# A change to a kernel

A Trainium2 kernel in raw Bass. Each change is traced through the code before it is run; then its result is given, and at the end why.

## The inputs

From the reference program:

~~~python
kernel_name = 'mk_early_fusion_embed_d1_tok_img768_r4_80bb74'
~~~

The reference program's inputs, by name, type and shape:

~~~text
x: float32 [32, 3, 96, 96]
x_txt: int32 [32, 32]
L0_tok_W: float32 [192, 3840]
L0_tok_b: float32 [192]
L0_tok_gamma: float32 [192]
L0_tok_beta: float32 [192]
L0_txt_weight: float32 [50257, 192]
L0_attn_qkv_w: float32 [576, 192]
L0_attn_qkv_b: float32 [576]
L0_attn_proj_w: float32 [192, 192]
L0_attn_proj_b: float32 [192]
L0_ffn_f_know: float32 [128, 192, 128]
L0_ffn_r_know: float32 [128, 128, 192]
L0_ffn_W_fk: float32 [192, 64]
L0_ffn_b_fk: float32 [64]
L0_ffn_W_rk: float32 [192, 64]
L0_ffn_b_rk: float32 [64]
L0_ffn_emb_fk: float32 [128, 64]
L0_ffn_emb_rk: float32 [128, 64]
~~~

## The kernel

This version passes the check below. Parts that the changes do not touch are left out, as marked.

~~~python
from contextlib import ExitStack
import numpy as np
import concourse.bass as bass
from concourse import mybir
F32 = mybir.dt.float32
BF16 = mybir.dt.bfloat16
I32 = mybir.dt.int32
U32 = mybir.dt.uint32
U16 = mybir.dt.uint16
ALU = mybir.AluOpType
ACT = mybir.ActivationFunctionType
AX = mybir.AxisListType
BATCH, CHANNELS, IMAGE, PATCH = 32, 3, 96, 16
D = 192
HALF = D // 2
# ... lines 16 to 19 left out
S = NPATCH + NTEXT
T = BATCH * S
# ... lines 22 to 30 left out
MARK = 3.0e38
# ... lines 32 to 59 stand in the diff
    with ctx:
        def sb(name, shape, dt=F32):
            return ctx.enter_context(nc.sbuf_tensor(name, shape, dt))
        sem = {}
        def S_(name):
            sem[name] = ctx.enter_context(nc.semaphore(name))
        def dram(name, shape, dt=F32):
# ... lines 67 to 74 stand in the diff
        ones_f = sb("ones_f", [P, P])
        upper_b = sb("upper_b", [P, P], BF16)
        ones_b = sb("ones_b", [P, P], BF16)
        upper_f = sb("upper_f", [P, P])
        upper_in = sb("upper_in", [P, P])
# ... lines 80 to 84 left out
        iota_e = sb("iota_e", [P, NE])
        iota_t = sb("iota_t", [P, max(SPILLS)])
        head_mask = sb("head_mask", [HALF, HH])
        early = sb("early", [P, 38 * D])
        wa = early[:, 0:16 * D].rearrange("p (s d) -> p s d", d=D)
        wl = early[:, 16 * D:24 * D].rearrange("p (s d) -> p s d", d=D)
# ... lines 91 to 110 stand in the diff
        tokT = sb("tokT", [HALF, 2, 4 * NPATCH])
# ... lines 112 to 134 left out
        srec = sb("srec", [S, HEADS])
# ... lines 136 to 142 stand in the diff
        t_q = sb("t_q", [P, P])
        t_e = sb("t_e", [P, 2, 2, NE])
# ... lines 145 to 151 stand in the diff
        idx = sb("idx", [P, NT, 2, 8], U32)
# ... lines 153 to 174 stand in the diff
        s_f = sb("s_f", [P, K4])
        s_i = sb("s_i", [P, 4, K4], I32)
        t_h = sb("t_h", [P, DEPTH, D])
# ... lines 178 to 189 stand in the diff
        turn_bank = [bank[0], bank[1], bank[6], bank[7]]
        ps_pred = bank[0:2]
        ps_true = bank[2:4]
        ps_front, ps_vp, ps_pt, ps_eo = bank[4], bank[5], bank[6], bank[7]
        for name in (
# ... lines 195 to 202 left out
            *[f"t_in{d}" for d in range(DEPTH)], "t_stat", "t_aggr", "t_eps", "t_rstd", "t_shift", "t_norm", "t_turn", "t_xt", "t_qmm",
# ... lines 204 to 214 stand in the diff
        block = ctx.enter_context(nc.Block())
        def own16(b, par):
            return b * 8 + (16 - 8 * par)
        def slots_of(eng, slot):
# ... lines 219 to 229 left out
        def is_static(b):
            return isinstance(b, int)
        def runs(b, lo, hi):
            return not is_static(b) or lo <= b <= hi
        def route_in_turn(step):
            for i in range(-3, NT):
                step(i)
        def part_of(i):
# ... lines 238 to 255 stand in the diff
            return j * (each // DEPTH) + (each - each // DEPTH * d)
        class Steps:
            def __init__(self, eng, name, per_tile):
                self.eng, self.sem, self.per, self.at, self.base = eng, sem[name], per_tile, per_tile, 0
            def start(self, i):
                assert self.at == self.per, self.at
                self.base, self.at = i * self.per, 0
            def done(self, ins):
                ins.then_inc(self.sem, 1)
                self.at += 1
            def wait(self):
                self.eng.wait_ge(self.sem, self.base + self.at)
# ... lines 268 to 271 left out
        def _(sp):
# ... lines 273 to 318 left out
            sp.wait_ge(sem["zeroed"], 2)
# ... lines 320 to 326 stand in the diff
                if runs(b, 0, BATCH - 1):
                    load_residual(b, par)
# ... lines 329 to 337 stand in the diff
                    load_images(quad(b, m, 2))
# ... lines 339 to 354 left out
            for i in range(DEPTH):
# ... lines 356 to 385 stand in the diff
                    sp.wait_ge(sem["summed2"], i - 1)
                sp.dma_start(t_h[:, i % 2, :], h1[i * P:(i + 1) * P, :]).then_inc(sem[f"res_in{i % 2}"], 16)
            def store_out(i):
                sp.wait_ge(sem["summed2"], i + 1)
                sp.dma_start(out_rows[i * P:(i + 1) * P, :], g_sum[:, i % DEPTH, :]).then_inc(sem[f"out_done{i % DEPTH}"], 16)
                if i + 2 < NT:
                    load_res(i + 2)
            def load_sums(g, n):
# ... lines 394 to 397 left out
                rows = slots_g[g][n * GROUP * P:(n + 1) * GROUP * P, :]
# ... lines 399 to 404 stand in the diff
                    sp.wait_ge(sem[f"spread{d}"], 16 * K4 * in_turn(d, end))
# ... lines 406 to 419 left out
        def _(pool):
# ... lines 421 to 525 left out
            def t_rstd(i):
# ... lines 527 to 530 left out
                nc.gpsimd.tensor_tensor(mv2[:, 1:2], mv2[:, 1:2], eps_col[:], ALU.add).then_inc(sem["t_eps"], 1)
# ... lines 532 to 534 left out
                nc.gpsimd.tensor_scalar(mv2[:, 3:4], mv2[:, 0:1], mv2[:, 2:3], -1.0, ALU.mult, ALU.mult).then_inc(sem["t_shift"], 1)
            def t_one_hot(i):
                if i >= 2:
                    pool.wait_ge(sem["t_pos"], i - 1)
# ... lines 539 to 547 stand in the diff
                nc.gpsimd.tensor_scalar(t_hot[:, i % 3], t_e[:, i % 2], MARK / 2, None, ALU.is_ge).then_inc(sem["t_hot"], 1)
# ... lines 549 to 554 left out
# ... lines 555 to 566 stand in the diff
                for k in range(K4):
                    nc.gpsimd.indirect_dma_start(g_in[:, i % DEPTH, k, 0:width], None, src,
                                                 bass.IndirectOffsetOnAxis(s_all[:, r - 1, i, k:k + 1], 0)).then_inc(sem[f"got{i % DEPTH}"], 16)
            def spread_sums(i):
                pool.wait_ge(sem["summed1"], i + 1)
# ... lines 572 to 597 stand in the diff
                for i in range(first, end):
                    fetch(2, i, slots_y[part_of(i)], D)
        @block.scalar
        def _(act):
            def copy_xt(b, par):
# ... lines 603 to 605 left out
                nc.scalar.activation(xnT[:, par], ps_front[0:HALF, 0:2 * S].rearrange("p (c s) -> p c s", c=2),
                                     ACT.Copy).then_inc(sem["xt_copied"], 1)
# ... lines 608 to 699 left out
            def t_query(i):
# ... lines 701 to 703 left out
                nc.scalar.activation(t_q[:], bank[1][:, 0:P], ACT.Identity, bias=rt_b[:, 0:1]).then_inc(sem["t_qd"], 1)
            def t_exped(i):
# ... lines 706 to 711 left out
# ... lines 712 to 718 stand in the diff
                if i + 3 < NT:
                    t_norm(i + 3)
                if i >= 0:
                    t_placed(i)
# ... lines 723 to 726 left out
# ... lines 727 to 748 stand in the diff
                d = j % DEPTH
                if j >= DEPTH:
                    act.wait_ge(sem[f"m_out{d}"], 16 * (in_turn(d, GROUPS) + j // DEPTH))
                for t in range(GROUP):
                    act.wait_ge(sem["m_mm1"], j * GROUP + t + 1)
                    nc.scalar.activation(m_y[:, d, t, :], bank[2 + t][:, 0:D], ACT.Copy).then_inc(sem["m_done1"], 1)
                act.wait_ge(sem["m_done1"], (j + 1) * GROUP)
                act.dma_start(slots_y[g][(j - FIRST_GROUP[g]) * GROUP * P:(j - FIRST_GROUP[g] + 1) * GROUP * P, :].rearrange("(p t) d -> p t d", p=P),
                              m_y[:, d]).then_inc(sem[f"m_out{d}"], 16)
# ... lines 758 to 761 left out
        def _(pe):
# ... lines 763 to 920 left out
            def t_logits(i):
# ... lines 922 to 925 left out
                nc.tensor.matmul(logits_of(i).rearrange("p r n -> p (r n)"), t_q[:], emb_t[:], start=True, stop=True).then_inc(sem["t_logit"], 1)
            def t_position(i):
                at = bank[3 + i % 2][:, 0:2 * NE]
                if i < NT:
                    pe.wait_ge(sem["t_hot"], i + 1)
# ... lines 931 to 937 stand in the diff
                if i < NT:
                    last = nc.tensor.matmul(at, upper_b[:], t_hot[:, i % 3].rearrange("p r n -> p (r n)"), start=(i == 0), stop=True)
# ... lines 940 to 951 left out
# ... lines 952 to 998 stand in the diff
                    pe.wait_ge(sem[f"h_in{d}"], 16 * (j // DEPTH + 1))
                if j >= 1:
                    pe.wait_ge(sem["m_xt1"], (j - 1) * GROUP + t + 1)
                nc.tensor.transpose(turn_bank[t][:, 0:P], m_h[:, d, t, :], ident[:]).then_inc(sem["m_turn1"], 1)
            def multiply_second(j, t, matrices, spill):
                pe.wait_ge(sem["m_xt1"], j * GROUP + t + 1)
                if j >= 1:
# ... lines 1006 to 1014 stand in the diff
                for t in range(0, GROUP, AHEAD):
                    for ahead in range(t + AHEAD, t + 2 * AHEAD):
                        if ahead < GROUP:
                            turn_second(j, ahead)
                        elif j + 1 < stop:
# ... lines 1020 to 1026 stand in the diff
                for jj in range(PART_GROUPS[g]):
# ... lines 1028 to 1038 stand in the diff
            def plain():
                dve.sem_inc(sem["dve_steps"], 1)
# ... lines 1041 to 1072 left out
            def take8(b, par, r):
                base = 16 * b + 4 * r
# ... lines 1075 to 1198 left out
                    dve.wait_ge(sem["t_hot"], i - 1)
# ... lines 1200 to 1202 left out
            def t_step(i):
# ... lines 1204 to 1209 left out
                if 0 <= i + 1 < NT:
# ... lines 1211 to 1243 stand in the diff
            steps.wait()
            nc.vector.sem_inc(sem["tiles_known"], 1)
# ... lines 1246 to 1256 stand in the diff
                                                          ALU.is_equal, ALU.mult, accum_out=s_f[:, k:k + 1])
                st.done(last)
                st.wait()
                st.done(nc.vector.scalar_tensor_tensor(s_i[:, 0], idf[:, i, r], float(size), s_f[:], ALU.mult, ALU.add))
                st.wait()
# ... lines 1262 to 1264 left out
                st.wait()
# ... lines 1266 to 1272 left out
            nc.vector.tensor_reduce(e_sum[:], e_all[:], AX.X, ALU.add).then_inc(sem["t_weights"], 1)
            dve.wait_ge(sem["t_exped"], NT)
            dve.wait_ge(sem["t_weights"], 3)
            nc.vector.scalar_tensor_tensor(z_all[:], z_all[:], 1e-8, e_sum[:], ALU.mult, ALU.add).then_inc(sem["t_weights"], 1)
            dve.wait_ge(sem["t_weights"], 4)
            nc.vector.reciprocal(e_sum[:], z_all[:]).then_inc(sem["t_weights"], 1)
# ... lines 1279 to 1303 stand in the diff
                d = i % DEPTH
                st.start(i)
                dve.wait_ge(sem[f"got{d}"], 16 * K4 * (i // DEPTH + 1 + (in_turn(d) if r == 2 else 0)))
                if i >= DEPTH:
                    dve.wait_ge(sem[f"spread{d}"], 16 * K4 * (i // DEPTH)) if r == 1 else dve.wait_ge(sem[f"out_done{d}"], 16 * (i // DEPTH))
                elif r == 2:
                    dve.wait_ge(sem[f"spread{d}"], 16 * K4 * in_turn(d))
                for k in range(K4):
# ... lines 1312 to 1316 left out
                    ins = nc.vector.scalar_tensor_tensor(g_sum[:, d, 0:width], g_in[:, d, k, 0:width], w,
# ... lines 1318 to 1322 left out
                if r == 2:
                    st.wait()
                    dve.wait_ge(sem[f"res_in{i % 2}"], 16 * (i // 2 + 1))
                    nc.vector.tensor_tensor(g_sum[:, d, :], g_sum[:, d, :], t_h[:, i % 2, :], ALU.add).then_inc(sem["summed2"], 1)
# ... lines 1327 to 1346 stand in the diff
        "w_qkv", "qk_bias", "row_vec", "w_proj", "f_know", "r_know", "w_route", "route_bias", "emb"]
def lay_out(x, x_txt, L0_tok_W, L0_tok_b, L0_tok_gamma, L0_tok_beta, L0_txt_weight, L0_attn_qkv_w,
# ... lines 1349 to 1365 left out
    rows = lambda *v: np.broadcast_to(np.stack(v)[None], (P, len(v), D))
# ... lines 1367 to 1393 left out
~~~

## The check

Each version is built for the chip and then run in the instruction-level simulator with its race detector on. The run must end, and the outputs must be finite and agree with the reference within bounds. A version can fail by a data race, a semaphore race, a deadlock, NaN or inf, wrong values, a read of memory that it has not written, or a refusal by the build. The simulator fills memory that was never written with NaN and refuses most reads of bytes that still belong to an earlier tile. The race detector takes semaphore waits and drains, with what follows from them, as order. Queue order serves between TensorE's matmuls and transposes, except in the row-tile case below; on another engine it does not order a compute instruction's write after an earlier compute instruction's read, whatever the distance. It also counts as data races, when nothing orders them, two engines on one PSUM bank and 32-partition quadrant, reads included; two matmuls from different row tiles of one tiling mode into one bank and quadrant; and two Pool instructions in which different Q7 cores both read or both write the same 16 partitions, the cores being counted from each operand's start partition. A wait on an engine's compute instruction covers its earlier compute instructions. Most reads of SBUF or PSUM bytes last written under another tensor's name are refused, padding included.

## Change 1, to the kernel above

~~~diff
--- before.py
+++ after.py
@@ -32,28 +32,26 @@
 NE, R, DS, K4 = 128, 128, 64, 4
 P = 128
 NT = T // P
-SPILL = T * K4 // P
-TILES = SPILL + NE
-SLOTS = TILES * P
 HALVED = P // 2
-PARTS = ((0, 7), (7, NT))
-SPILLS = (SPILL,) + tuple((end - first) * P * K4 // HALVED for first, end in PARTS)
-SPILL_AT = (0, SPILLS[0], SPILLS[0] + SPILLS[1])
-PART_ROWS = ((NE + SPILLS[1]) * HALVED, (NE + SPILLS[2]) * HALVED)
+PARTS = ((0, 9), (9, NT))
+SPILLS = tuple((end - first) * P * K4 // HALVED for first, end in PARTS for r in range(2))
+SPILL_AT = tuple(sum(SPILLS[:q]) for q in range(4))
+PART_ROWS = tuple((NE + SPILLS[2 * g]) * HALVED for g in range(2))
 PT = HEADS * (HD + 1)
 FIRST, LAST = 4, 24
 N_ZERO = 28
-ZERO_W = TILES * D // N_ZERO
+ZERO_X = tuple(-(-n // (P * 7)) * 7 * D // N_ZERO for n in PART_ROWS)
 ZERO_G = tuple(-(-n // (P * 7)) * 7 * R // N_ZERO for n in PART_ROWS)
 GROUP = 4
-GROUPS = TILES // GROUP
-MAIN = NE // GROUP
-PART_GROUPS = (PART_ROWS[0] // (GROUP * P), PART_ROWS[1] // (GROUP * P))
+PART_GROUPS = tuple(n // (GROUP * P) for n in PART_ROWS)
 PART_MAIN = NE * HALVED // (GROUP * P)
 FIRST_GROUP = (0, PART_GROUPS[0])
+GROUPS = sum(PART_GROUPS)
 DEPTH = 4
 AHEAD = 2
-R_CHUNK = 8
+CHUNK = 8
+CHUNKS = NE // CHUNK
+LATE = 13
 def build(nc, a_x, l_x, text_ids, w_shift_a, w_shift_l, w_mid_a, w_mid_l, tok_vec, tok_bias, vocab,
           w_qkv, qk_bias, row_vec, w_proj, f_know, r_know, w_route, route_bias, emb, out):
     ctx = ExitStack()
@@ -67,8 +65,8 @@
             return nc.dram_tensor(name, shape, dt, kind="Internal").ap()
         h0 = dram("h0", [T, D])
         h1 = dram("h1", [T, D])
-        slots_x = dram("slots_x", [SLOTS, D])
-        slots_h = dram("slots_h", [SLOTS, R])
+        slots_x = [dram(f"slots_x{g}", [ZERO_X[g] * N_ZERO * P // D, D]) for g in range(2)]
+        slots_h = [dram(f"slots_h{g}", [PART_ROWS[g], R]) for g in range(2)]
         slots_g = [dram(f"slots_g{g}", [ZERO_G[g] * N_ZERO * P // R, R]) for g in range(2)]
         slots_y = [dram(f"slots_y{g}", [PART_ROWS[g], D]) for g in range(2)]
         ident = sb("ident", [P, P])
@@ -91,20 +89,24 @@
         wma = early[:, 24 * D:28 * D].rearrange("p (s d) -> p s d", d=D)
         wml = early[:, 28 * D:30 * D].rearrange("p (s d) -> p s d", d=D)
         text = early[:, 30 * D:38 * D].rearrange("p (s d) -> p s d", d=D)
-        m_w = early[:, 0:DEPTH * GROUP * 2 * P].rearrange("p (g t f) -> p g t f", g=DEPTH, t=GROUP)
-        m_x = early[:, DEPTH * GROUP * 2 * P:DEPTH * GROUP * (2 * P + D)].rearrange("p (g t f) -> p g t f", g=DEPTH, t=GROUP)
+        m_x = early[:, 0:DEPTH * GROUP * D].rearrange("p (g t f) -> p g t f", g=DEPTH, t=GROUP)
+        m_h = early[:, 0:DEPTH * GROUP * R].rearrange("p (g t f) -> p g t f", g=DEPTH, t=GROUP)
+        xn_from = DEPTH * GROUP * D
+        xn_all = early[:, xn_from:xn_from + NT * D].rearrange("p (i d) -> p i d", d=D)
+        g_in = early[:, xn_from:xn_from + DEPTH * K4 * D].rearrange("p (g k d) -> p g k d", g=DEPTH, k=K4)
+        g_sum = early[:, xn_from + NT * D:xn_from + (NT + DEPTH) * D].rearrange("p (g d) -> p g d", d=D)
+        w_rt = sb("w_rt", [HALF, 2, P])
+        rt_b = sb("rt_b", [P, 1])
+        emb_t = sb("emb_t", [P, 2 * NE])
+        shared_from = (nc.sbuf_base + 31) // 32 * 32
         tok_row = sb("tok_row", [P, 2, D])
         tok_b = sb("tok_b", [HALF, 2])
         qkv = sb("qkv", [HALF, 2, 3 * D])
         qk_b = sb("qk_b", [HALF, 4])
         row_b = sb("row_b", [P, 2, D])
         wp = sb("wp", [HALF, 2, D])
-        w_rt = sb("w_rt", [HALF, 2, P])
-        rt_b = sb("rt_b", [P, 1])
         emb_n = sb("emb_n", [P, 2, DS])
-        emb_t = sb("emb_t", [P, 2 * NE])
-        shared_from = nc.sbuf_base
-        zero = sb("zero", [P, ZERO_W])
+        zero = sb("zero", [P, max(ZERO_X)])
         ids = sb("ids", [P, 8], I32)
         xa = sb("xa", [P, 4, HALO, HALO])
         xl = sb("xl", [P, 4, HALO, HALO // 2])
@@ -136,7 +138,11 @@
         pT = sb("pT", [S, 2, HH * S])
         oT = sb("oT", [HALF, 2, S])
         h1b = sb("h1b", [S, 2, D])
-        xn_all = sb("xn_all", [P, NT, D])
+        emb_s = sb("emb_s", [P, 2, DS])
+        emb_m = sb("emb_m", [P, 8])
+        late_from = shared_from + LATE * CHUNK * 2 * R * 4
+        assert nc.sbuf_base <= late_from
+        sb("pad", [P, (late_from - nc.sbuf_base) // 4])
         t_stat = sb("t_stat", [P, 2, 8])
         t_mv = sb("t_mv", [P, 2, 4])
         t_xT = sb("t_xT", [HALF, 2, P])
@@ -145,7 +151,7 @@
         t_junk = sb("t_junk", [P, 2, 2, NE])
         t_hot = sb("t_hot", [P, 3, 2, NE], BF16)
         t_seen = sb("t_seen", [P, 2, 2, NE], BF16)
-        seen_before = sb("seen_before", [P, NE], BF16)
+        seen_before = sb("seen_before", [P, 2, NE], BF16)
         top = sb("top", [P, NT, 2, 8])
         t_four = sb("t_four", [P, 2, 2, 8])
         t_nm = sb("t_nm", [P, NT, 2])
@@ -153,22 +159,20 @@
         e_all = sb("e_all", [P, NT, 2, K4])
         e_sum = sb("e_sum", [P, NT, 2])
         z_all = sb("z_all", [P, NT, 2])
-        count = sb("count", [P, 3, NE])
-        emb_s = sb("emb_s", [P, 2, DS])
-        emb_m = sb("emb_m", [P, 8])
-        ntile_i = sb("ntile_i", [P, 6], I32)
-        ntile = sb("ntile", [P, 3])
-        ntile_b = sb("ntile_b", [P, 3, NE])
-        ends = sb("ends", [P, 3])
+        count = sb("count", [P, 4, NE])
+        ntile_i = sb("ntile_i", [P, 2, 4], I32)
+        ntile = sb("ntile", [P, 4])
+        ntile_b = sb("ntile_b", [P, 4, NE])
+        ends = sb("ends", [P, 4])
         ended = sb("ended", [P, sum(SPILLS)])
-        shared_from = (shared_from + 31) // 32 * 32
-        pad = NE * D * 4 - (nc.sbuf_base - shared_from)
-        if pad > 0:
-            sb("pad", [P, pad // 4 + 8])
+        shared_size = NE * 2 * R * 4
+        assert nc.sbuf_base <= shared_from + shared_size, (nc.sbuf_base, shared_from + shared_size)
+        sb("rest", [P, (shared_from + shared_size - nc.sbuf_base) // 4 + 8])
+        f_all = nc.alloc_sbuf_tensor_at("f_all", [P, NE, 2 * R], F32, offset=shared_from)
         r_all = nc.alloc_sbuf_tensor_at("r_all", [P, NE, D], F32, offset=shared_from)
-        place = sb("place", [P, NT, 2, NE])
+        place = sb("place", [P, 2, NT, NE])
         idf = sb("idf", [P, NT, 2, K4])
-        base = sb("base", [P, 3, NE])
+        base = sb("base", [P, 4, NE])
         s_at = sb("s_at", [P, NE])
         s_over = sb("s_over", [P, NE])
         s_hit = sb("s_hit", [P, K4, NE])
@@ -178,12 +182,8 @@
         weights = sb("weights", [P, NT, 2, K4])
         tile_e = sb("tile_e", [P, sum(SPILLS)], I32)
         s_all = sb("s_all", [P, 2, NT, K4], I32)
-        g_in = m_x
-        g_sum = sb("g_sum", [P, DEPTH, D])
-        m_xT = sb("m_xT", [P, GROUP, 2 * P])
-        m_quarters = m_xT[:].rearrange("p t (q s) -> p t q s", q=4)
-        m_halves = m_quarters[:, :, 0:4:3, :]
-        m_h = sb("m_h", [P, DEPTH, GROUP, R])
+        m_xT = place[:, 0].rearrange("p i n -> p (i n)")[:, 0:GROUP * 8 * HALVED].rearrange("p (t c s) -> p t c s", t=GROUP, c=2)
+        m_halves = m_xT.rearrange("p t c (q s) -> p t c q s", q=4)[:, :, :, 0:4:3, :]
         m_y = sb("m_y", [P, DEPTH, GROUP, D])
         m_yh = m_y[:].rearrange("p g t f -> p (g t f)")[:, 0:DEPTH * GROUP * R].rearrange("p (g t f) -> p g t f", g=DEPTH, t=GROUP)
         bank = [ctx.enter_context(nc.psum_tensor(f"bank{i}", [P, 512], F32)) for i in range(8)]
@@ -204,11 +204,11 @@
             "t_qd", "t_logit", "t_peak", "t_index", "t_marked", "t_exped", "t_hot", "t_seen", "t_pos", "t_placed",
             "t_weights", "fresh", "base_steps",
             "base_products", "tiles_known",
-            "halves_cleared", "slot_steps0", "slot_steps1", "slots_known0", "slots_known1", "sent0", "sent1",
+            "weights_known", "halves_cleared", "f_in0", "f_in1", "slot_steps0", "slot_steps1", "slots_known0", "slots_known1", "sent0", "sent1",
             *[f"got{d}" for d in range(DEPTH)], "sum_steps1", "sum_steps2", "summed1", "summed2",
             *[f"spread{d}" for d in range(DEPTH)], "r_in",
             "res_in0", "res_in1", *[f"out_done{d}" for d in range(DEPTH)], "pool_steps",
-            *[f"{n}{d}" for d in range(DEPTH) for n in ("m_in", "h_in", "m_out", "m_over", "m_w")],
+            *[f"{n}{d}" for d in range(DEPTH) for n in ("m_in", "h_in", "m_out")],
             *[f"{n}{r}" for r in range(2) for n in ("m_turn", "m_xt", "m_mm", "m_done")],
         ):
             S_(name)
@@ -238,18 +238,15 @@
             return 0 if i < PARTS[0][1] else 1
         def own(i, par, each):
             return i * (each // 2) + (each - each // 2 * par)
-        def groups_of(eng, body):
-            for j in range(DEPTH):
-                body(j, j % DEPTH, False)
-            with eng.Fori(DEPTH, MAIN - 2 * DEPTH + 1, DEPTH) as j:
-                for d in range(DEPTH):
-                    body(j + d, d, False)
-            for j in range(MAIN - DEPTH, MAIN + DEPTH):
-                body(j, j % DEPTH, j >= MAIN)
-            with eng.Fori(MAIN + DEPTH, GROUPS - DEPTH, DEPTH) as j:
-                for d in range(DEPTH):
-                    body(j + d, d, True)
-            body(GROUPS - 1, (GROUPS - 1) % DEPTH, True)
+        def first_order(g):
+            main = list(range(PART_MAIN))
+            spill = list(range(PART_MAIN, PART_GROUPS[g]))
+            return main + spill if g == 0 else spill + main
+        def matrix_numbers(eng, q, jj):
+            at = SPILL_AT[q] + (jj - PART_MAIN) * 2 * GROUP
+            return nc.values_load_multi_w_load_instructions(
+                tile_e[0:1, at:at + 2 * GROUP], engines=[eng], min_val=0, max_val=NE - 1,
+                skip_runtime_bounds_check_because="tile_e is a count of matrices, cut off at NE - 1")[1]
         def in_turn(d, n=NT):
             return len(range(d, n, DEPTH))
         def own_d(j, d, each):
@@ -320,7 +317,7 @@
             def store_h1(b, par):
                 sp.wait_ge(sem["h1_done"], b + 1)
                 sp.dma_start(h1[bass.ds(b * S, S), :], h1b[:, par, :]).then_inc(sem[f"h1_out{par}"], 16)
-            slots_flat = slots_x.rearrange("(p s) d -> p (s d)", p=P)
+            slots_x_flat = [rows.rearrange("(p s) d -> p (s d)", p=P) for rows in slots_x]
             slots_g_flat = [rows.rearrange("(p s) d -> p (s d)", p=P) for rows in slots_g]
             def slot(b, m):
                 par = m % 2
@@ -329,9 +326,8 @@
                 if par == 0 and runs(b, 0, BATCH - 4):
                     load_h0(b + 3, 1)
                 if runs(b, 2, BATCH - 3):
-                    sp.dma_start(slots_flat[:, bass.ds((b - 2) * ZERO_W, ZERO_W)], zero[:]).then_inc(sem["slots_zeroed"], 16)
-                    for g, width in enumerate(ZERO_G):
-                        sp.dma_start(slots_g_flat[g][:, bass.ds((b - 2) * width, width)], zero[:, 0:width]).then_inc(sem["slots_zeroed"], 16)
+                    for rows, width in zip(slots_x_flat + slots_g_flat, ZERO_X + ZERO_G):
+                        sp.dma_start(rows[:, bass.ds((b - 2) * width, width)], zero[:, 0:width]).then_inc(sem["slots_zeroed"], 16)
                 if runs(b, 3, BATCH + 1):
                     store_h1(b - 3, 1 - par)
                 if m == 0 and runs(b, 0, BATCH - 12):
@@ -356,30 +352,41 @@
                 load_h1(i)
             for par in range(2):
                 sp.wait_ge(sem[f"h1_out{par}"], 16 * (BATCH // 2))
+            def load_f(c):
+                sp.dma_start(f_all[0:HALF, c * CHUNK:(c + 1) * CHUNK, :],
+                             f_know[:, c * CHUNK:(c + 1) * CHUNK, :]).then_inc(sem["f_in0" if c < LATE else "f_in1"], 16)
+            sp.wait_ge(sem["slots_zeroed"], 4 * 16 * N_ZERO)
             for i in range(DEPTH, NT):
                 load_h1(i)
-            def load_spill(matrices, rows, j, d):
-                numbers = nc.values_load_multi_w_load_instructions(
-                    tile_e[0:1, bass.ds((j - MAIN) * GROUP, GROUP)], engines=[mybir.EngineType.SP], min_val=0, max_val=NE - 1,
-                    skip_runtime_bounds_check_because="tile_e is a count of matrices, cut off at NE - 1")[1]
-                for t, e in enumerate(numbers):
-                    sp.dma_start(m_w[0:rows, d, t:t + 1, 0:matrices.shape[2]],
-                                 matrices[:, bass.ds(e, 1), :]).then_inc(sem[f"m_over{d}"], 16)
-            def load_first(j, d, spill):
-                if not is_static(j) or j >= DEPTH:
-                    sp.wait_ge(sem["m_mm0"], (j - DEPTH + 1) * GROUP)
-                if spill:
-                    load_spill(f_know, HALF, j, d)
-                else:
-                    sp.dma_start(m_w[0:HALF, d, :, :], f_know[:, bass.ds(j * GROUP, GROUP), :]).then_inc(sem[f"m_w{d}"], 16)
+                load_f(i - DEPTH)
+            sp.wait_ge(sem["weights_known"], 1)
             sp.wait_ge(sem["tiles_known"], 1)
-            groups_of(sp, load_first)
-            sp.wait_ge(sem["slots_known0"], NT)
-            sp.wait_ge(sem["sent0"], 16 * K4 * 9)
-            sp.wait_ge(sem["sent1"], 16 * K4 * 8)
-            sp.wait_ge(sem["m_mm0"], TILES)
-            for e in range(0, NE, R_CHUNK):
-                sp.dma_start(r_all[:, e:e + R_CHUNK, :], r_know[:, e:e + R_CHUNK, :]).then_inc(sem["r_in"], 16)
+            for c in range(LATE, CHUNKS):
+                load_f(c)
+            def load_rows(g, n):
+                j = FIRST_GROUP[g] + n
+                d = j % DEPTH
+                if j >= DEPTH:
+                    sp.wait_ge(sem["m_turn0"], (j - DEPTH + 1) * GROUP)
+                at = first_order(g)[n] * GROUP * P
+                sp.dma_start(m_x[:, d], slots_x[g][at:at + GROUP * P, :].rearrange("(p t) d -> p t d", p=P)).then_inc(sem[f"m_in{d}"], 16)
+            def load_r(c):
+                last_use = -(-(c + 1) * CHUNK * D // (CHUNK * 2 * R)) - 1
+                sp.wait_ge(sem["m_mm0"], (FIRST_GROUP[1] + PART_GROUPS[1] - PART_MAIN + last_use + 1) * GROUP)
+                sp.dma_start(r_all[:, c * CHUNK:(c + 1) * CHUNK, :], r_know[:, c * CHUNK:(c + 1) * CHUNK, :]).then_inc(sem["r_in"], 16)
+            for g, (first, end) in enumerate(PARTS):
+                sp.wait_ge(sem[f"sent{g}"], 16 * K4 * (end - first))
+                for n in range(DEPTH):
+                    load_rows(g, n)
+                chunk = 0
+                for n in range(PART_GROUPS[g]):
+                    if n + DEPTH < PART_GROUPS[g]:
+                        load_rows(g, n + DEPTH)
+                    while g == 1 and chunk < CHUNKS and n > PART_GROUPS[1] - PART_MAIN + -(-(chunk + 1) * CHUNK * D // (CHUNK * 2 * R)) - 1:
+                        load_r(chunk)
+                        chunk += 1
+            for c in range(chunk, CHUNKS):
+                load_r(c)
             out_rows = out.rearrange("b s d -> (b s) d")
             def load_res(i):
                 if i >= 2:
@@ -399,6 +406,7 @@
                 sp.dma_start(m_h[:, d], rows.rearrange("(p t) d -> p t d", p=P)).then_inc(sem[f"h_in{d}"], 16)
             load_res(0)
             load_res(1)
+            sp.wait_ge(sem["m_turn0"], GROUPS * GROUP)
             for g, (first, end) in enumerate(PARTS):
                 sp.wait_ge(sem["summed1"], end)
                 for d in range(DEPTH):
@@ -539,9 +547,8 @@
                 if i >= 1:
                     pool.wait_ge(sem["t_hot"], i)
                     if i == PARTS[1][0]:
-                        nc.gpsimd.tensor_tensor(seen_before[:], t_seen[:, (i - 1) % 2, 1], t_hot[:, (i - 1) % 3, 1], ALU.add)
-                        nc.gpsimd.memset(t_seen[:, i % 2, 1], 0.0)
-                        nc.gpsimd.tensor_tensor(t_seen[:, i % 2, 0], t_seen[:, (i - 1) % 2, 0], t_hot[:, (i - 1) % 3, 0], ALU.add).then_inc(sem["t_seen"], 1)
+                        nc.gpsimd.tensor_tensor(seen_before[:], t_seen[:, (i - 1) % 2], t_hot[:, (i - 1) % 3], ALU.add)
+                        nc.gpsimd.memset(t_seen[:, i % 2], 0.0).then_inc(sem["t_seen"], 1)
                     else:
                         nc.gpsimd.tensor_tensor(t_seen[:, i % 2], t_seen[:, (i - 1) % 2], t_hot[:, (i - 1) % 3], ALU.add).then_inc(sem["t_seen"], 1)
                 pool.wait_ge(sem["t_marked"], i + 1)
@@ -555,12 +562,12 @@
             pool.wait_ge(sem["t_hot"], NT)
             pool.wait_ge(sem["t_pos"], NT - 1)
             nc.gpsimd.tensor_tensor(t_seen[:, NT % 2], t_seen[:, (NT - 1) % 2], t_hot[:, (NT - 1) % 3], ALU.add).then_inc(sem["t_seen"], 1)
-            pool.wait_ge(sem["slots_zeroed"], 3 * 16 * N_ZERO)
+            pool.wait_ge(sem["slots_zeroed"], 4 * 16 * N_ZERO)
             for i in range(NT):
                 pool.wait_ge(sem["slots_known0"], i + 1)
                 for k in range(K4):
-                    nc.gpsimd.indirect_dma_start(slots_x, bass.IndirectOffsetOnAxis(s_all[:, 0, i, k:k + 1], 0),
-                                                 xn_all[:, i, :], None).then_inc(sem[f"sent{i % 2}"], 16)
+                    nc.gpsimd.indirect_dma_start(slots_x[part_of(i)], bass.IndirectOffsetOnAxis(s_all[:, 0, i, k:k + 1], 0),
+                                                 xn_all[:, i, :], None).then_inc(sem[f"sent{part_of(i)}"], 16)
             def fetch(r, i, src, width):
                 if i >= DEPTH:
                     pool.wait_ge(sem[f"summed{r}"], i - DEPTH + 1)
@@ -572,26 +579,16 @@
                 for k in range(K4):
                     nc.gpsimd.indirect_dma_start(slots_g[part_of(i)], bass.IndirectOffsetOnAxis(s_all[:, 1, i, k:k + 1], 0),
                                                  g_sum[:, i % DEPTH, 0:R], None).then_inc(sem[f"spread{i % DEPTH}"], 16)
-            def load_rows(j, d):
-                if not is_static(j) or j >= DEPTH:
-                    pool.wait_ge(sem["m_turn0"], (j - DEPTH + 1) * GROUP)
-                nc.gpsimd.dma_start(m_x[:, d], slots_x[bass.ds(j * (GROUP * P), GROUP * P), :].rearrange(
-                    "(p t) d -> p t d", p=P)).then_inc(sem[f"m_in{d}"], 16)
-            pool.wait_ge(sem["sent0"], 16 * K4 * 9)
-            pool.wait_ge(sem["sent1"], 16 * K4 * 8)
-            for d in range(DEPTH):
-                load_rows(d, d)
-            with pool.Fori(DEPTH, GROUPS - DEPTH, DEPTH) as j:
+            for g, (first, end) in enumerate(PARTS):
+                pool.wait_ge(sem[f"sent{g}"], 16 * K4 * (end - first))
+            for g, (first, end) in enumerate(PARTS):
                 for d in range(DEPTH):
-                    load_rows(j + d, d)
-            load_rows(GROUPS - 1, (GROUPS - 1) % DEPTH)
-            for d in range(DEPTH):
-                pool.wait_ge(sem[f"m_out{d}"], 16 * in_turn(d, GROUPS))
-            for i in range(NT):
-                fetch(1, i, slots_h, R)
-                if i >= 1:
-                    spread_sums(i - 1)
-            spread_sums(NT - 1)
+                    pool.wait_ge(sem[f"m_out{d}"], 16 * in_turn(d, FIRST_GROUP[g] + PART_GROUPS[g]))
+                for i in range(first, end):
+                    fetch(1, i, slots_h[g], R)
+                    if i > first:
+                        spread_sums(i - 1)
+                spread_sums(end - 1)
             for g, (first, end) in enumerate(PARTS):
                 for d in range(DEPTH):
                     pool.wait_ge(sem[f"m_out{d}"], 16 * (in_turn(d, GROUPS) + in_turn(d, FIRST_GROUP[g] + PART_GROUPS[g])))
@@ -712,7 +709,7 @@
                 last.then_inc(sem["t_exped"], 1)
             def t_placed(i):
                 act.wait_ge(sem["t_pos"], i + 1)
-                nc.scalar.activation(place[:, i], bank[3 + i % 2][:, 0:2 * NE].rearrange("p (r n) -> p r n", r=2), ACT.Copy).then_inc(sem["t_placed"], 1)
+                nc.scalar.activation(place[:, :, i], bank[3 + i % 2][:, 0:2 * NE].rearrange("p (r n) -> p r n", r=2), ACT.Copy).then_inc(sem["t_placed"], 1)
             def t_step(i):
                 if 0 <= i + 2 < NT:
                     t_turned(i + 2)
@@ -727,22 +724,20 @@
             route_in_turn(t_step)
             act.wait_ge(sem["t_weights"], 1)
             nc.scalar.activation(e_all[:], e_all[:], ACT.Exp).then_inc(sem["t_weights"], 1)
-            def keep_first(j, d):
-                if not is_static(j) or j >= DEPTH:
-                    act.wait_ge(sem[f"m_out{d}"], own_d(j - DEPTH, d, 16))
+            def keep_first(g, n):
+                j = FIRST_GROUP[g] + n
+                d = j % DEPTH
+                if j >= DEPTH:
+                    act.wait_ge(sem[f"m_out{d}"], 16 * (j // DEPTH))
                 for t in range(GROUP):
                     act.wait_ge(sem["m_mm0"], j * GROUP + t + 1)
                     nc.scalar.activation(m_yh[:, d, t, :], bank[2 + t][:, 0:R], ACT.Copy).then_inc(sem["m_done0"], 1)
                 act.wait_ge(sem["m_done0"], (j + 1) * GROUP)
-                act.dma_start(slots_h[bass.ds(j * (GROUP * P), GROUP * P), :].rearrange("(p t) d -> p t d", p=P),
-                              m_yh[:, d]).then_inc(sem[f"m_out{d}"], 16)
-            for j in range(DEPTH):
-                keep_first(j, j)
-            with act.Fori(DEPTH, GROUPS - 2 * DEPTH, DEPTH) as j:
-                for d in range(DEPTH):
-                    keep_first(j + d, d)
-            for j in range(GROUPS - DEPTH - 1, GROUPS):
-                keep_first(j, j % DEPTH)
+                at = first_order(g)[n] * GROUP * P
+                act.dma_start(slots_h[g][at:at + GROUP * P, :].rearrange("(p t) d -> p t d", p=P), m_yh[:, d]).then_inc(sem[f"m_out{d}"], 16)
+            for g in range(2):
+                for n in range(PART_GROUPS[g]):
+                    keep_first(g, n)
             for d in range(DEPTH):
                 act.wait_ge(sem[f"m_out{d}"], 16 * in_turn(d, GROUPS))
             def keep_second(g, j):
@@ -931,7 +926,7 @@
                 if i >= 2:
                     pe.wait_ge(sem["t_placed"], i - 1)
                 if i == NT:
-                    nc.tensor.matmul(bank[3 + NT % 2][:, 2 * NE:3 * NE], ones_b[:], seen_before[:], start=True, stop=True)
+                    nc.tensor.matmul(bank[3 + NT % 2][:, 2 * NE:4 * NE], ones_b[:], seen_before[:].rearrange("p r n -> p (r n)"), start=True, stop=True)
                 if i >= 1:
                     pe.wait_ge(sem["t_seen"], i)
                     last = nc.tensor.matmul(at, ones_b[:], t_seen[:, i % 2].rearrange("p r n -> p (r n)"), start=True, stop=(i == NT))
@@ -952,47 +947,61 @@
             pe.wait_ge(sem["base_steps"], 1)
             pe.wait_ge(sem["t_exped"], NT)
             pe.wait_ge(sem["t_placed"], NT)
-            for q, part in enumerate((0, 2, 1)):
+            for q, part in enumerate((2, 3, 0, 1)):
                 last = nc.tensor.transpose(bank[0][:, q * P:(q + 1) * P], count[:, part, :], ident[:])
             last.then_inc(sem["base_products"], 1)
-            pe.wait_ge(sem["base_steps"], 7)
-            for q in range(3):
+            pe.wait_ge(sem["base_steps"], 5)
+            for q in range(4):
                 last = nc.tensor.matmul(bank[1][:, q * NE:(q + 1) * NE], ntile_b[:, q, :], upper_f[:], start=True, stop=True)
             last.then_inc(sem["base_products"], 1)
-            nc.tensor.matmul(bank[6][:, 0:3], upper_in[:], ntile[:], start=True, stop=True).then_inc(sem["base_products"], 1)
-            pe.wait_ge(sem["base_steps"], 13)
+            nc.tensor.matmul(bank[6][:, 0:4], upper_in[:], ntile[:], start=True, stop=True).then_inc(sem["base_products"], 1)
+            pe.wait_ge(sem["base_steps"], 11)
             nc.tensor.matmul(bank[3][:, 0:sum(SPILLS)], ones_f[:], ended[:], start=True, stop=True).then_inc(sem["base_products"], 1)
-            def turn_first(j, d, t, spill):
+            def turn_first(j, t):
+                d = j % DEPTH
                 if t == 0:
-                    pe.wait_ge(sem[f"m_in{d}"], own_d(j, d, 16))
-                    if spill:
-                        pe.wait_ge(sem[f"m_over{d}"], own_d(j - MAIN, d, 16 * GROUP))
-                    else:
-                        pe.wait_ge(sem[f"m_w{d}"], own_d(j, d, 16))
-                if not is_static(j) or j >= 1:
+                    pe.wait_ge(sem[f"m_in{d}"], 16 * (j // DEPTH + 1))
+                if j >= 1:
                     pe.wait_ge(sem["m_xt0"], (j - 1) * GROUP + t + 1)
                 for c in range(2):
                     last = nc.tensor.transpose(turn_bank[t][0:HALF, c * P:(c + 1) * P], m_x[:, d, t, c:D:2], ident[:])
                 last.then_inc(sem["m_turn0"], 1)
-            def multiply_first(j, d, t):
+            def multiply_first(j, t, matrices, spill):
                 pe.wait_ge(sem["m_xt0"], j * GROUP + t + 1)
-                if not is_static(j) or j >= 1:
+                if j >= 1:
                     pe.wait_ge(sem["m_done0"], (j - 1) * GROUP + t + 1)
-                for c in range(2):
-                    last = nc.tensor.matmul(bank[2 + t][:, 0:R], m_xT[0:HALF, t, c * P:(c + 1) * P],
-                                            m_w[0:HALF, d, t, c * R:(c + 1) * R], start=(c == 0), stop=(c == 1))
+                for h, matrix in enumerate(matrices):
+                    for c in range(2):
+                        if spill:
+                            last = nc.tensor.matmul(bank[2 + t][:, 0:R], m_xT[0:HALF, t, c, h * P:(h + 1) * P], matrix[:, c * R:(c + 1) * R],
+                                                    start=(h == 0 and c == 0), stop=(h == 1 and c == 1))
+                        else:
+                            last = nc.tensor.matmul(bank[2 + t][h * HALVED:(h + 1) * HALVED, 0:R], m_halves[0:HALF, t, c, h, :],
+                                                    matrix[:, c * R:(c + 1) * R], start=(c == 0), stop=(c == 1))
                 last.then_inc(sem["m_mm0"], 1)
-            def first_product(j, d, spill):
-                for t in range(GROUP):
-                    if t + AHEAD < GROUP:
-                        turn_first(j, d, t + AHEAD, spill)
-                    elif not (is_static(j) and j == GROUPS - 1):
-                        turn_first(j + 1, (d + 1) % DEPTH, t + AHEAD - GROUP, spill or (is_static(j) and j == MAIN - 1))
-                    multiply_first(j, d, t)
+            def first_product(g, n, matrices, spill):
+                j = FIRST_GROUP[g] + n
+                for t in range(0, GROUP, AHEAD):
+                    for ahead in range(t + AHEAD, t + 2 * AHEAD):
+                        if ahead < GROUP:
+                            turn_first(j, ahead)
+                        elif n + 1 < PART_GROUPS[g]:
+                            turn_first(j + 1, ahead - GROUP)
+                    for now in range(t, t + AHEAD):
+                        multiply_first(j, now, matrices[2 * now:2 * now + 2], spill)
             pe.wait_ge(sem["tiles_known"], 1)
-            for t in range(AHEAD):
-                turn_first(0, 0, t, False)
-            groups_of(pe, first_product)
+            pe.wait_ge(sem["f_in0"], 16 * LATE)
+            for g in range(2):
+                for t in range(AHEAD):
+                    turn_first(FIRST_GROUP[g], t)
+                for n, jj in enumerate(first_order(g)):
+                    if g == 0 and jj == LATE:
+                        pe.wait_ge(sem["f_in1"], 16 * (CHUNKS - LATE))
+                    if jj < PART_MAIN:
+                        matrices = [f_all[0:HALF, jj * 2 * GROUP + e, :] for e in range(2 * GROUP)]
+                    else:
+                        matrices = [f_all[0:HALF, bass.ds(e, 1), :].squeeze(1) for e in matrix_numbers(mybir.EngineType.PE, 2 * g, jj)]
+                    first_product(g, n, matrices, jj >= PART_MAIN)
             def turn_second(j, t):
                 d = j % DEPTH
                 if t == 0:
@@ -1006,9 +1015,9 @@
                     pe.wait_ge(sem["m_done1"], (j - 1) * GROUP + t + 1)
                 for h, matrix in enumerate(matrices):
                     if spill:
-                        last = nc.tensor.matmul(bank[2 + t][:, 0:D], m_xT[:, t, h * P:(h + 1) * P], matrix, start=(h == 0), stop=(h == 1))
+                        last = nc.tensor.matmul(bank[2 + t][:, 0:D], m_xT[:, t, 0, h * P:(h + 1) * P], matrix, start=(h == 0), stop=(h == 1))
                     else:
-                        last = nc.tensor.matmul(bank[2 + t][h * HALVED:(h + 1) * HALVED, 0:D], m_halves[:, t, h, :], matrix, start=True, stop=True)
+                        last = nc.tensor.matmul(bank[2 + t][h * HALVED:(h + 1) * HALVED, 0:D], m_halves[:, t, 0, h, :], matrix, start=True, stop=True)
                 last.then_inc(sem["m_mm1"], 1)
             def second_product(g, j, matrices, spill):
                 stop = FIRST_GROUP[g] + PART_GROUPS[g]
@@ -1020,7 +1029,7 @@
                             turn_second(j + 1, ahead - GROUP)
                     for now in range(t, t + AHEAD):
                         multiply_second(j, now, matrices[2 * now:2 * now + 2], spill)
-            pe.wait_ge(sem["r_in"], 16 * (NE // R_CHUNK))
+            pe.wait_ge(sem["r_in"], 16 * (NE // CHUNK))
             for g in range(2):
                 for t in range(AHEAD):
                     turn_second(FIRST_GROUP[g], t)
@@ -1028,11 +1037,7 @@
                     if jj < PART_MAIN:
                         matrices = [r_all[:, jj * 2 * GROUP + e, :] for e in range(2 * GROUP)]
                     else:
-                        at = SPILL_AT[1 + g] + (jj - PART_MAIN) * 2 * GROUP
-                        numbers = nc.values_load_multi_w_load_instructions(
-                            tile_e[0:1, at:at + 2 * GROUP], engines=[mybir.EngineType.PE], min_val=0, max_val=NE - 1,
-                            skip_runtime_bounds_check_because="tile_e is a count of matrices, cut off at NE - 1")[1]
-                        matrices = [r_all[:, bass.ds(e, 1), :].squeeze(1) for e in numbers]
+                        matrices = [r_all[:, bass.ds(e, 1), :].squeeze(1) for e in matrix_numbers(mybir.EngineType.PE, 2 * g + 1, jj)]
                     second_product(g, FIRST_GROUP[g] + jj, matrices, jj >= PART_MAIN)
         @block.vector
         def _(dve):
@@ -1211,33 +1216,29 @@
                     t_indices(i + 1)
                     t_marks(i + 1)
             route_in_turn(t_step)
-            steps = Steps(dve, "base_steps", 16)
+            steps = Steps(dve, "base_steps", 14)
             steps.start(0)
             dve.wait_ge(sem["t_pos"], NT + 1)
-            steps.done(nc.vector.tensor_copy(count[:], bank[3 + NT % 2][:, 0:3 * NE].rearrange("p (r n) -> p r n", r=3)))
+            steps.done(nc.vector.tensor_copy(count[:], bank[3 + NT % 2][:].rearrange("p (q n) -> p q n", q=4)))
             nc.vector.tensor_copy(idf[:], idx[:, :, :, 0:K4])
             nc.vector.tensor_tensor(e_all[:], top[:, :, :, 0:K4], top[:, :, :, 0:1].to_broadcast([P, NT, 2, K4]), ALU.subtract).then_inc(sem["t_weights"], 1)
             dve.wait_ge(sem["base_products"], 1)
-            totals = bank[0][:, 0:3 * P:P]
-            steps.done(nc.vector.tensor_scalar(ntile_i[:, 0:1], totals[:, 0:1], float(P - 1), None, ALU.add))
-            steps.done(nc.vector.tensor_scalar(ntile_i[:, 1:3], totals[:, 1:3], float(HALVED - 1), None, ALU.add))
+            steps.done(nc.vector.tensor_scalar(ntile_i[:, 0], bank[0][:, 0:4 * P:P], float(HALVED - 1), None, ALU.add))
             steps.wait()
-            steps.done(nc.vector.tensor_scalar(ntile_i[:, 3:4], ntile_i[:, 0:1], 7, None, ALU.logical_shift_right))
-            steps.done(nc.vector.tensor_scalar(ntile_i[:, 4:6], ntile_i[:, 1:3], 6, None, ALU.logical_shift_right))
+            steps.done(nc.vector.tensor_scalar(ntile_i[:, 1], ntile_i[:, 0], 6, None, ALU.logical_shift_right))
             steps.wait()
-            steps.done(nc.vector.tensor_scalar(ntile[:], ntile_i[:, 3:6], -1.0, 0.0, ALU.add, ALU.max))
+            steps.done(nc.vector.tensor_scalar(ntile[:], ntile_i[:, 1], -1.0, 0.0, ALU.add, ALU.max))
             steps.wait()
-            steps.done(nc.vector.tensor_copy(ntile_b[:], ntile[:].unsqueeze(2).to_broadcast([P, 3, NE])))
+            steps.done(nc.vector.tensor_copy(ntile_b[:], ntile[:].unsqueeze(2).to_broadcast([P, 4, NE])))
             dve.wait_ge(sem["base_products"], 2)
-            steps.done(nc.vector.tensor_tensor(base[:], bank[1][:, 0:3 * NE].rearrange("p (r n) -> p r n", r=3),
-                                               iota_e[:].unsqueeze(1).to_broadcast([P, 3, NE]), ALU.subtract))
+            steps.done(nc.vector.tensor_tensor(base[:], bank[1][:].rearrange("p (q n) -> p q n", q=4),
+                                               iota_e[:].unsqueeze(1).to_broadcast([P, 4, NE]), ALU.subtract))
             dve.wait_ge(sem["base_products"], 3)
-            nc.vector.tensor_copy(ends[:], bank[6][:, 0:3])
+            nc.vector.tensor_copy(ends[:], bank[6][:, 0:4])
             steps.wait()
-            steps.done(nc.vector.tensor_scalar(base[:, 0], base[:, 0], float(P), float(P * (NE - 1)), ALU.mult, ALU.add))
-            steps.done(nc.vector.tensor_scalar(base[:, 1:3], base[:, 1:3], float(HALVED), float(HALVED * (NE - 1)), ALU.mult, ALU.add))
+            steps.done(nc.vector.tensor_scalar(base[:], base[:], float(HALVED), float(HALVED * (NE - 1)), ALU.mult, ALU.add))
             steps.wait()
-            for q in range(3):
+            for q in range(4):
                 steps.done(nc.vector.tensor_scalar(ended[:, SPILL_AT[q]:SPILL_AT[q] + SPILLS[q]], iota_t[:, 0:SPILLS[q]], ends[:, q:q + 1], None, ALU.is_ge))
             dve.wait_ge(sem["base_products"], 4)
             steps.done(nc.vector.tensor_scalar(tile_e[:], bank[3][:, 0:sum(SPILLS)], float(NE - 1), None, ALU.min))
@@ -1246,11 +1247,11 @@
             slot_steps = [Steps(dve, f"slot_steps{r}", 6) for r in range(2)]
             def find_slots(r, i):
                 st = slot_steps[r]
-                q, size = (1 + part_of(i), HALVED) if r else (0, P)
+                q, size = 2 * part_of(i) + r, HALVED
                 st.start(i)
-                st.done(nc.vector.scalar_tensor_tensor(s_over[:], place[:, i, r], float(size), base[:, q], ALU.is_ge, ALU.mult))
+                st.done(nc.vector.scalar_tensor_tensor(s_over[:], place[:, r, i], float(size), base[:, q], ALU.is_ge, ALU.mult))
                 st.wait()
-                st.done(nc.vector.tensor_tensor(s_at[:], s_over[:], place[:, i, r], ALU.add))
+                st.done(nc.vector.tensor_tensor(s_at[:], s_over[:], place[:, r, i], ALU.add))
                 st.wait()
                 for k in range(K4):
                     last = nc.vector.scalar_tensor_tensor(s_hit[:, k, :], iota_e[:], idf[:, i, r, k:k + 1], s_at[:],
@@ -1279,25 +1280,21 @@
             dve.wait_ge(sem["t_weights"], 5)
             nc.vector.tensor_tensor(weights[:], e_all[:], e_sum[:].unsqueeze(3).to_broadcast([P, NT, 2, K4]), ALU.mult).then_inc(sem["t_weights"], 1)
             dve.wait_ge(sem["t_weights"], 6)
+            nc.vector.sem_inc(sem["weights_known"], 1)
+            nc.vector.memset(m_xT, 0.0).then_inc(sem["halves_cleared"], 1)
+            dve.wait_ge(sem["halves_cleared"], 1)
             def turned_first(j):
                 for t in range(GROUP):
                     dve.wait_ge(sem["m_turn0"], j * GROUP + t + 1)
-                    if not is_static(j) or j >= 1:
+                    if j >= 1:
                         dve.wait_ge(sem["m_mm0"], (j - 1) * GROUP + t + 1)
-                    nc.vector.tensor_copy(m_xT[0:HALF, t, :], turn_bank[t][0:HALF, 0:2 * P]).then_inc(sem["m_xt0"], 1)
-            turned_first(0)
-            with dve.Fori(1, GROUPS - DEPTH + 1, DEPTH) as j:
-                for d in range(DEPTH):
-                    turned_first(j + d)
-            dve.wait_ge(sem["m_mm0"], GROUPS * GROUP)
-            nc.vector.memset(m_xT[:], 0.0).then_inc(sem["halves_cleared"], 1)
-            dve.wait_ge(sem["halves_cleared"], 1)
+                    nc.vector.tensor_copy(m_halves[0:HALF, t], turn_bank[t][0:HALF, 0:2 * P].rearrange("p (c h s) -> p c h s", c=2, h=2)).then_inc(sem["m_xt0"], 1)
             def turned_second(j):
                 for t in range(GROUP):
                     dve.wait_ge(sem["m_turn1"], j * GROUP + t + 1)
                     if j >= 1:
                         dve.wait_ge(sem["m_mm1"], (j - 1) * GROUP + t + 1)
-                    nc.vector.tensor_copy(m_halves[:, t], turn_bank[t][:, 0:P].rearrange("p (h s) -> p h s", h=2)).then_inc(sem["m_xt1"], 1)
+                    nc.vector.tensor_copy(m_halves[:, t, 0], turn_bank[t][:, 0:P].rearrange("p (h s) -> p h s", h=2)).then_inc(sem["m_xt1"], 1)
             sums = [None, Steps(dve, "sum_steps1", K4 - 1), Steps(dve, "sum_steps2", K4)]
             def sum_back(r, i, width):
                 st = sums[r]
@@ -1327,20 +1324,21 @@
             def first_sums(i):
                 find_slots(1, i)
                 sum_back(1, i, R)
-            def beside(g, tiles, step):
+            def beside(turned, g, tiles, step):
                 done = 0
                 for n in range(PART_GROUPS[g]):
-                    turned_second(FIRST_GROUP[g] + n)
+                    turned(FIRST_GROUP[g] + n)
                     while done < len(tiles) and (done + 1) * PART_GROUPS[g] <= (n + 1) * len(tiles):
                         step(tiles[done])
                         done += 1
                 assert done == len(tiles)
             def output(i):
                 sum_back(2, i, D)
-            for i in range(*PARTS[0]):
-                first_sums(i)
-            beside(0, range(*PARTS[1]), first_sums)
-            beside(1, range(*PARTS[0]), output)
+            for n in range(PART_GROUPS[0]):
+                turned_first(n)
+            beside(turned_first, 1, range(*PARTS[0]), first_sums)
+            beside(turned_second, 0, range(*PARTS[1]), first_sums)
+            beside(turned_second, 1, range(*PARTS[0]), output)
             for i in range(*PARTS[1]):
                 output(i)
 _INS = ["a_x", "l_x", "text_ids", "w_shift_a", "w_shift_l", "w_mid_a", "w_mid_l", "tok_vec", "tok_bias", "vocab",
~~~

### Trace

1. Hunks in order.
- Constants: PARTS, SPILLS, SPILL_AT, PART_ROWS, ZERO_X, PART_GROUPS, GROUPS, LATE.
- DRAM: `slots_x` and `slots_h` are split by part.
- - SBUF: `m_x`, `m_h`, `xn_all`, `g_in`, `g_sum` are now views of `early` at new offsets. `f_all` overlays the shared range. `m_xT` becomes a view of `place[:, 0]`. `count`, `base`, `ntile` get four parts.
- Semaphores: `weights_known`, `f_in0` and `f_in1` come in; `m_over` and `m_w` go.
- SP: zeroing, `load_f`, `load_rows`, `load_r`, a wait on `m_turn0`.
- Pool: `seen_before`, sends by part, fetches by part.
- ACT: `place` layout, `keep_first`.
- PE: counts, base products, first product by halves.
- DVE: base steps, `find_slots`, `turned_first`, `beside`.

2. Constants. The old waits on 9 + 8 sends give NT = 17. SPILLS = (72,72,64,64), SPILL_AT = (0,72,144,208), sum 272. PART_ROWS = (12800,12288), PART_GROUPS = (25,24), PART_MAIN = 16, GROUPS = 49. ZERO_X = (720,672) gives 13440 and 12544 rows, which cover the parts. Four zero DMAs over 28 batches match `4 * 16 * N_ZERO`.

3. Views of `early`, 7296 floats. `m_x` takes 0..3071, `xn_all` 3072..6335, `g_in` 3072..6143, `g_sum` 6336..7103. Is `g_in` filled while sends still read `xn_all`? Pool waits for both `sent0` and `sent1` in full first. Does `m_h` overwrite `m_x` too soon? SP waits on `m_turn0` at 196, all 49 groups. The name stays `early`.

4. Shared range. `f_all` is 131072 bytes; 13 chunks of 8192 end at `late_from`, where the routing tiles start. Chunks 0..12 follow the `h1_out` and `slots_zeroed` waits. Chunks 13..15 follow `weights_known` and `tiles_known`, which come after the last uses of `e_all`, `count`, `ended` and `idx`. Hidden users of `emb_n` cannot be checked. The visible tiles sum to about 206400 bytes against about 208 KiB, and lines 80 to 84 are left out; five [P, P] F32 tiles would add 2560, so the space probably suffices.

5. Does `load_r` overwrite live matrices? Chunk c covers bytes 6144c to 6144(c+1). For c = 0, last_use is 0 and the wait is `m_mm0` at 34*4, the end of j = 33, which is main group 0 of part 1. For c = 15, last_use is 11 and the wait is 45*4. Part 1 runs its 8 spill groups first (j = 25..32), so the dynamic reads of `f_all` are finished.

6. Counts. At i = 9 Pool puts both ranks into `seen_before` and clears `t_seen[:, 1]`. Its own wait `t_hot` at 9 covers the add at i = 8 that read those bytes. One increment of `t_seen` remains. Columns 0:256 of bank 4 hold part 1 and 256:512 part 0. The order `(2, 3, 0, 1)` gives q = 2g + r, as `find_slots` uses it.

7. Base steps. count 1, ntile_i 2 and 3, ntile 4, ntile_b 5: PE waits 5. Subtract 6, scale 7, ended 8..11: PE waits 11. tile_e is 12. The 14 in `Steps` only serves `start`, whose assert passes. `ends` is covered by the wait on step 7.

8. First product. `m_xT` needs 2048 of 2176 floats. The memset fills it; the copies fill quarters 0 and 3. A spill matmul reads quarters 0-1, then 2-3, and accumulates in one group. The main halves write partitions 0-63 and 64-127, so `start` on the second clears only its own quadrants, as the Trainium skill's PSUM page describes. Values hold.

9. First-product handshakes. At j = 25, d = 1, the seventh load of that slot gives `16 * (25 // 4 + 1)` = 112. `turn_first(j + 1, 0)` waits for `m_xt0` at 4j+1, already due. `keep_first` waits `m_out` at 16*(j//4). No cycle appears. DVE meets `first_sums(0)` only after part 0 is fully turned, and its fetch needs only part 0's stores.

10. Now the removed block: Pool used to wait `m_out{d}` at `16 * in_turn(d, GROUPS)` before any first fetch. Which later accesses relied on this? ACT reads `bank[2 + t]` in `keep_first` up to j = 48, signalling `m_done0` up to 196. PE later writes those same banks in `multiply_second`. Its waits are `m_xt1` at j*4+t+1 and, only `if j >= 1:`, `m_done1`. For j = 0 nothing names `m_done0`.

11. Does another path order ACT's reads of j = 48 before PE's write at second j = 0?
- PE itself last waited on `m_done0` at 47*4+t+1, which covers j = 47 only.
- `r_in` follows from `m_mm0` up to 180, which are PE increments.
- `h_in0` follows from SP's waits: `m_turn0` 196 (PE), `summed1` 9 (DVE), and `spread{d}` for tiles 0..8 (Pool).
- Pool's fetches and spreads of tiles 0..8 come after `m_out{d}` at `16 * in_turn(d, 25)`, stores of groups 0..24 only.
- DVE's `turned_second(0)` follows `turned_first(48)` and `first_sums(8)`; those wait `m_turn0`, `m_mm0`, `got` and `spread` of part 0.

12. Could `first_sums(9)`, which does depend on all 49 stores, come earlier? In `beside(turned_second, 0, range(9,17), first_sums)` the first step needs 25 <= (n+1)*8, so n = 3. It runs after `turned_second(3)`, so the multiplies of groups 0..3 can start without it. Lines 394 to 397 and 406 to 419 are left out; `load_sums` there feeds PE through `h_in`, and no printed line there adds a wait on ACT's last group.

13. Consequence: ACT's read of bank 2..5 for j = 48 and PE's `start=True` write at second j = 0 touch the same bank and quadrants with nothing between them. By time ACT would normally be long finished, since the `m_h` load intervenes, but the detector sees a pair that nothing orders. The Trainium skill's PSUM page asks for a semaphore guard by bank and quadrant.

14. Weighing. Slot arithmetic, aliases, accumulation and progress hold as printed. The fault is the lost edge from ACT's last `keep_first` to PE's first `multiply_second`, present on every schedule as an unordered pair. The forecast is a data race on PSUM banks 2 to 5. The residual doubts are a wait in the left-out SP lines and the space total.

Verdict before the run: it fails with a data race (chance of passing: 14 in 100).

### Result

The version failed with a data race.

~~~text
PsumBankConflict: PSUM bank conflict (core 0): PE WRITE(bank2) and the earlier Activation READ(bank2) both use PSUM bank 2, partitions 0-31, and nothing orders them: the earlier instruction is Activation instruction #856 and engine PE is only synchronized with Activation instructions through #854.
Prior Instruction I-3832 : ACT Activation wait:S[m_mm0]>=193 out=[dt.float32@m_y_set:[[3072, 128], [1, 128]]] in=[dt.float32@bank2_set:[[512, 128], [1, 128]], 0, 1, 0] func=ActivationFunctionType.Copy  update:S[m_done0]++1
Current Instruction I-9802 :  PE Matmult wait:S[m_xt1]>=1 out=[dt.float32@bank2_set:[[512, 64], [1, 192]]] in=[dt.float32@r_all_50_set:[[24576, 128], [1, 192]], dt.float32@place_set:[[4352, 128], [1, 64]]] start_tensor_calc=True stop_tensor_calc=True tile_size=(128, 64) tile_position=(0, 0) 
~~~

## Trying a fix

Steps 10 to 13 found this: Activation #856 reads bank2 after `m_mm0` 193, and PE, synchronized through #854, overwrites it after `m_xt1` 1. At second-product j = 0, `multiply_second` must wait per t on `m_done0` 193 to 196; later groups inherit that order.

~~~diff
--- before.py
+++ after.py
@@ -1014,4 +1014,6 @@
                 if j >= 1:
                     pe.wait_ge(sem["m_done1"], (j - 1) * GROUP + t + 1)
+                else:
+                    pe.wait_ge(sem["m_done0"], (GROUPS - 1) * GROUP + t + 1)
                 for h, matrix in enumerate(matrices):
                     if spill:
~~~

The four waits at j = 0 cover the last reads of banks 2 to 5. `m_done0` ends at 49 * 4 = 196, and `keep_first` needs only `m_mm0` and its own stores, so no cycle arises. The neighbouring handovers hold: `m_turn1` covers PE's last reads of `m_xT`, and `m_xt0` covers DVE's reads of the turn banks. What remains is a fault later in the second product or the output sums, which the first failure would have hidden. Chance of passing: 82 in 100.

The patched version passed the check.

The run confirms that the data race is gone and that the second product and the output sums brought no further fault in the check. It does not show the behaviour on a chip, where the patched version was not run. The patch cures the fault: each of the four waits names the last read of its own bank, so no wider order is added and no part of the change is given up.

## Why change 1 failed

The rule comes from the check: two engines on one PSUM bank and quadrant need an order between them.

The old kernel reached an order indirectly. Pool waited for `m_out{d}` at `16 * in_turn(d, GROUPS)` before any first fetch. In the old order of DVE's code, `first_sums` of part 0 stood before `turned_second(0)` and waited for those fetches through `got{d}`, and PE's wait on `m_xt1` carried that order to its first `multiply_second`. In the changed version `first_sums` of part 0 still comes first, but Pool's fetches for it wait only for the stores of groups 0 to 24, so the chain no longer reaches ACT's reads for group 48.

On a chip an overlap would raise a collision and spoil data, by the Trainium skill's PSUM page. Whether the accesses would overlap in time was not run; the `m_h` load in between makes it doubtful.

The trace in hindsight. The forecast before the first run was right. Steps 10 to 13 decided it, and they hold. Step 11's path through `load_sums` rested partly on left-out lines, as step 12 says; the message settles that doubt, since it reports no order for the pair. Step 4's space total was an estimate with lines left out; the run got past the build, so space was no obstacle. The patched version passed with waits on `m_done0` alone, so no second fault stood behind the first in the check.

To carry over. When a whole-phase wait is narrowed to a part, check every pair of accesses that the wait ordered, the last PSUM reads of the old phase against the first writes of the next to the same banks among them, above all where the next phase's own guard is skipped for j = 0.
